# A change to a kernel

A Trainium2 kernel in raw Bass. Each change is traced through the code before it is run; then its result is given, and at the end why.

## The inputs

From the reference program:

~~~python
kernel_name = 'mk_xattn_ffn_d1_seqx_r2_94b504'
~~~

The reference program's inputs, by name, type and shape:

~~~text
x: float32 [32, 256, 512]
ctx_1024: float32 [32, 256, 512]
mask_BxS2_bf1: bool [32, 256]
mask_BxSxS2_bk0: bool [32, 256, 256]
L0_xattn_Wq: float32 [512, 512]
L0_xattn_Wk: float32 [512, 512]
L0_xattn_Wv: float32 [512, 512]
L0_xattn_Wo: float32 [512, 512]
L0_ffn_tile_sigs: float32 [8, 32]
L0_ffn_W: float32 [8, 512, 512]
L0_ffn_b: float32 [8, 512]
~~~

## The kernel

This version passes the check below. Parts that the changes do not touch are left out, as marked.

~~~python
from contextlib import ExitStack
import numpy as np
import concourse.bass as bass
from concourse import mybir
F32 = mybir.dt.float32
F32R = mybir.dt.float32r
I32 = mybir.dt.int32
U32 = mybir.dt.uint32
U8 = mybir.dt.uint8
ALU = mybir.AluOpType
ACT = mybir.ActivationFunctionType
AX = mybir.AxisListType
P = 128
# ... lines 14 to 20 left out
EPS = 1e-5
# ... lines 22 to 24 left out
NE, DP = 8, 32
# ... lines 26 to 29 left out
def wait_alone(eng, sem, value, passed):
    wait(eng, sem, value)
    if not isinstance(value, int):
        eng.sem_inc(passed, 1)
def wait(eng, sem, value):
    if isinstance(value, int) and value <= 0:
# ... lines 36 to 53 stand in the diff
    if name.startswith("PT"):
        return (0, 1)
# ... lines 56 to 63 stand in the diff
class Form:
    def __init__(self, nb, nbk, depth):
        self.nb, self.nbk, self.depth = nb, nbk, depth
        self.groups = B // nb
        self.c = 2 * nb
        self.slots = nb * nbk
        self.nt = self.slots // 2
        self.first_block = NBLKS - nbk
        c, nt, nbk = self.c, self.nt, self.nbk
        pt = lambda q: [f"PT{q}.{n}" for n in range(nbk)]
# ... lines 74 to 94 stand in the diff
    with top:
        def sb(name, shape, dt=F32, stack=top):
            return stack.enter_context(nc.sbuf_tensor(name, shape, dt))
        def sem(name):
            return top.enter_context(nc.semaphore(name))
        pS = top.enter_context(nc.psum_tensor("pS", [P, 2, 2 * 512], F32))
        pT = top.enter_context(nc.psum_tensor("pT", [P, 2, 512], F32))
        pA = top.enter_context(nc.psum_tensor("pA", [P, 2, 512], F32))
        ident = sb("ident", [P, P])
        neg_half = sb("neg_half", [P, 1])
# ... lines 105 to 147 left out
        pool_passed, dve_passed, sync_passed = sem("pool_passed"), sem("dve_passed"), sem("sync_passed")
# ... lines 149 to 153 left out
        with nc.Block() as block:
            @block.sync
            def _(sp):
                sp.dma_start(mask_early[:], mask[0:NBLKS - 1].rearrange("k p b q j -> p k (b q j)")).then_inc(mask_loaded, 16)
                sp.dma_start(ident[:], ident_d).then_inc(consts_loaded, 16)
                sp.dma_start(route[:], route_d).then_inc(consts_loaded, 16)
                sp.dma_start(pe_sb[:], pe_t).then_inc(consts_loaded, 16)
                sp.dma_start(sig[:], sigs_t).then_inc(consts_loaded, 16)
# ... lines 162 to 165 left out
            def _(pool):
                pool.memset(neg_half[:], -0.5).then_inc(half_set, 1)
                pool.wait_ge(half_set, 1)
            @block.scalar
            def _(act):
                for n, k in enumerate("qkvo"):
                    act.wait_ge(w_loaded[n], 16)
                    act.copy(w_hi[k][:].rearrange("p c n -> p (c n)"), w_raw[:, n, :]).then_inc(w_hi_ready, 1)
                act.wait_ge(w_hi_ready, 4)
            @block.vector
            def _(dve):
# ... lines 177 to 189 left out
                for h in range(2):
                    sc = pA[:, h, 0:NE]
# ... lines 192 to 231 left out
            def _(pe):
# ... lines 233 to 259 left out
        for f, tag in ((SHORT, "s"), (FULL, "f")):
            st = ExitStack()
            d = f.depth
            f.x_sb = sb(f"x_{tag}", [P, d, f.c, DM], F32, st)
            f.ctx_raw = sb(f"ctx_raw_{tag}", [P, f.slots, KC, BK], F32, st)
            f.ctx_hi = sb(f"ctx_hi_{tag}", [P, KC, f.slots, BK], F32R, st)
            f.ctx_lo = sb(f"ctx_lo_{tag}", [P, KC, f.slots, BK], F32R, st)
            f.mask_u8 = sb(f"mask_u8_{tag}", [P, f.c, f.nbk, BK], U8, st)
            f.pad_u8 = sb(f"pad_u8_{tag}", [P, f.c], U8, st)
            f.pad_big = sb(f"pad_big_{tag}", [P, f.c], F32, st)
# ... lines 270 to 276 stand in the diff
            f.qt = sb(f"qt_{tag}", [P, d, KC, f.c * P], F32, st)
            f.kd = sb(f"kd_{tag}", [P, d, f.slots, KC, HG * BK], F32, st)
            f.vd = sb(f"vd_{tag}", [P, d, f.slots, H // 2, 2 * DH], F32, st)
            f.s_sb = sb(f"s_{tag}", [P, d, f.nbk, H * BK], F32, st)
            f.row = sb(f"row_{tag}", [P, 2, 4, H], F32, st)
            f.pt = sb(f"pt_{tag}", [P, f.nbk, H // 2, P], F32, st)
# ... lines 283 to 291 left out
        mask_in = sem("mask_in")
        ctx_hi_ready = sem("ctx_hi_ready")
        ctx_lo_ready = sem("ctx_lo_ready")
        stat_ready = sem("stat_ready")
# ... lines 296 to 301 stand in the diff
        xt_done = sem("xt_done")
        k_done = sem("k_done")
        v_done = sem("v_done")
        q_done = sem("q_done")
# ... lines 306 to 313 left out
        pt_done = sem("pt_done")
# ... lines 315 to 319 left out
        t_drained = [sem(f"t_drained_{b}") for b in range(2)]
        a_drained = [sem(f"a_drained_{b}") for b in range(2)]
        y_stored = [sem(f"y_stored_{b}") for b in range(2)]
        def sync_part(sp, f):
            c = f.c
# ... lines 325 to 333 stand in the diff
            def load_ctx(g):
                b0 = first_batch(g)
                wait(sp, ctx_lo_ready, g)
                for b in range(f.nb):
                    for n in range(f.nbk):
                        sp.dma_start(f.ctx_raw[:, b * f.nbk + n, :, :],
                                     ctx_t[bass.ds(b0 + b, 1), f.first_block + n].rearrange("a p c k -> (a p) c k"))\
                            .then_inc(ctx_loaded, 16)
            def load_mask(g):
                b0 = first_batch(g)
                wait_alone(sp, bias_ready, g * c, sync_passed)
                for n in range(f.nbk):
                    sp.dma_start(f.mask_u8[:, :, n, :],
# ... lines 347 to 388 stand in the diff
            c = f.c
            for d in range(f.depth):
                pool.memset(f.kd[:, d], 0.0).then_inc(zeroed, 1)
                pool.memset(f.vd[:, d], 0.0).then_inc(zeroed, 1)
            def ctx_low(g):
                wait(pool, ctx_hi_ready, g + 1)
# ... lines 395 to 411 stand in the diff
                wait(pool, s_drained, (g + 1 - f.depth) * (c * f.nbk))
                wait_alone(pool, pad_ready, g + 1, pool_passed)
                for q in range(c):
                    pool.tensor_scalar(f.bias[:, d, q].rearrange("p n k -> p (n k)"),
# ... lines 416 to 440 stand in the diff
                    group(i)
        def scalar_part(act, f):
            c = f.c
            def ctx_high(g):
                act.wait_ge(ctx_loaded, 16 * f.slots * (g + 1))
                wait(act, v_done, f.nt * g)
                act.copy(f.ctx_hi[:].rearrange("p c s k -> p s c k"), f.ctx_raw[:]).then_inc(ctx_hi_ready, 1)
            def xt_high(g, q):
                act.wait_ge(xt_done, g * c + q + 1)
                act.copy(f.xt_hi[:, :, q * P:(q + 1) * P], pT[:, q % 2, :].rearrange("p (c n) -> p c n", c=KC))\
                    .then_inc(xt_hi_ready, 1)
            def k_copy(g, d):
                if isinstance(g, int) and g == 0:
                    act.wait_ge(zeroed, 2 * f.depth)
                for t in range(f.nt):
# ... lines 456 to 462 left out
                    ins.then_inc(a_drained[a_banks("K0")[0]], 1)
            def v_copy(g, d):
                for t in range(f.nt):
                    act.wait_ge(v_done, g * f.nt + t + 1)
                    src = pA[:, a_banks("V0")[0], :].rearrange("p (r e c) -> p r e c", r=H // 2, e=2)
                    for s in range(2):
                        for e in range(2):
                            ins = act.copy(f.vd[e * BK:(e + 1) * BK, d, 2 * t + s, :, e * DH:(e + 1) * DH],
                                           src[s * BK:(s + 1) * BK, :, e, :])
                    ins.then_inc(a_drained[a_banks("V0")[0]], 1)
            def q_copy(g, d, m):
                act.wait_ge(q_done, g * KC + m + 1)
                b = a_banks(f"Q{m}")[0]
                act.copy(f.qt[:, d, m, :], pA[:, b, 0:c * P]).then_inc(a_drained[b], 1)
            def exps(i, q):
                act.wait_ge(shifted, (i * c + q + 1) * f.nbk)
                t = f.s_sb[:, q % f.depth]
                act.activation(t, t, ACT.Exp, scale=-SCALE).then_inc(exp_ready, 1)
# ... lines 481 to 487 stand in the diff
                act.copy(f.ot_hi[:].rearrange("p c n -> p (c n)"), pT[:, q % 2, :]).then_inc(ot_hi_ready, 1)
# ... lines 489 to 548 stand in the diff
                        xt_high(i, q)
                    for m in range(KC):
                        q_copy(i, 0, m)
                    for q in range(c):
                        exps(i, q)
# ... lines 554 to 558 left out
        def vector_part(dve, f):
            c = f.c
            def moments(g, d, q):
                n = g * c + q
                dve.wait_ge(x_loaded[d][q], (16 // f.depth) * (g - d) + 16)
                dve.bn_stats(f.stat[:, q, :], f.x_sb[:, d, q, :]).then_inc(stat_ready, 1)
                wait(dve, xn_ready, n + 1 - c)
                wait_alone(dve, stat_ready, n + 1, dve_passed)
                dve.bn_aggr(f.mom[:, q, :], f.stat[:, q, :]).then_inc(mom_ready, 1)
            def xt_low(g, q):
                dve.wait_ge(xt_hi_ready, g * c + q + 1)
                t = slice(q * P, (q + 1) * P)
                dve.tensor_tensor(f.xt_lo[:, :, t], pT[:, q % 2, :].rearrange("p (c n) -> p c n", c=KC),
                                  f.xt_hi[:, :, t].bitcast(F32), ALU.subtract).then_inc(t_drained[q % 2], 2)
# ... lines 573 to 578 stand in the diff
                    ring = (q * f.nbk + k) % 2
                    dve.tensor_tensor(f.s_sb[:, q % f.depth, k, :].rearrange("p (h k) -> p h k", h=H),
                                      pS[:, ring, :].rearrange("p (h k) -> p h k", h=H),
                                      f.bias[:, d, q, k:k + 1, :].broadcast_to([P, H, BK]), ALU.add).then_inc(s_drained, 1)
                dve.wait_ge(s_drained, (n + 1) * f.nbk)
                t = f.s_sb[:, q % f.depth].rearrange("p n (h k) -> p h n k", h=H)
                dve.tensor_reduce(f.row[:, q % 2, 0, :], t, AX.XY, ALU.max).then_inc(max_ready, 1)
                dve.wait_ge(max_ready, n + 1)
                for k in range(f.nbk):
# ... lines 588 to 597 stand in the diff
                t = f.s_sb[:, q % f.depth].rearrange("p n (h k) -> p h n k", h=H)
                dve.tensor_reduce(f.row[:, q % 2, 1, :], t, AX.XY, ALU.add).then_inc(sum_ready, 1)
                dve.wait_ge(sum_ready, n + 1)
                dve.tensor_scalar(f.row[:, q % 2, 2, :], f.row[:, q % 2, 1, :], TINY, None, ALU.max).then_inc(floored, 1)
                dve.wait_ge(floored, n + 1)
                dve.reciprocal(f.row[:, q % 2, 3, :], f.row[:, q % 2, 2, :]).then_inc(inv_ready, 1)
            def o_scale(i, q):
# ... lines 605 to 608 left out
                wait(dve, ot_done, n)
                dve.tensor_tensor(f.o_sb[:].rearrange("p (h e) -> p h e", h=H),
                                  pA[:, b, :].rearrange("p (h e) -> p h e", h=H),
                                  f.row[:, q % 2, 3, :].unsqueeze(2).broadcast_to([P, H, DH]), ALU.mult)\
                    .then_inc(a_drained[b], 1)
            def ot_low(i, q):
                dve.wait_ge(ot_hi_ready, i * c + q + 1)
                dve.tensor_tensor(f.ot_lo[:].rearrange("p c n -> p (c n)"), pT[:, q % 2, :],
# ... lines 617 to 678 stand in the diff
                        moments(i, 0, q)
                    for q in range(c):
                        xt_low(i, q)
# ... lines 682 to 688 stand in the diff
                group(0)
                with dve.Fori(1, f.groups) as i:
                    group(i)
        def tensor_part(pe, f):
            c = f.c
            def t_free(kind, i, name, b):
                wait(pe, t_drained[b], f.t.before(kind, i, name, b))
            def a_free(kind, i, name):
                b = a_banks(name)[0]
                wait(pe, a_drained[b], f.a.before(kind, i, name, b))
                return b
            def a_copied(kind, i, name):
                b = a_banks(name)[0]
                pe.wait_ge(a_drained[b], f.a.after(kind, i, name, b))
# ... lines 703 to 706 left out
            def transpose_x(kind, i, g, q):
                b = q % 2
                pe.wait_ge(xn_ready, g * c + q + 1)
                t_free(kind, i, f"XT{q}", b)
                for k in range(KC):
                    mm = pe.transpose(pT[:, b, k * P:(k + 1) * P], f.xn[:, q, k * P:(k + 1) * P], ident[:])
                mm.then_inc(xt_done, 1)
            def project_k(kind, i, g):
# ... lines 715 to 725 left out
            def project_v(kind, i, g):
# ... lines 727 to 734 left out
            def project_q(kind, i, m):
                if m == 0:
                    for q in range(c):
                        if q >= c - 2:
                            pe.wait_ge(t_drained[q % 2], f.t.after(kind, i, f"XT{q}", q % 2))
# ... lines 740 to 744 left out
            def scores(kind, i, g, d, q):
                for n in range(f.nbk):
                    u = (g * c + q) * f.nbk + n
                    ring = (q * f.nbk + n) % 2
                    wait(pe, s_drained, u - 1)
# ... lines 750 to 757 left out
            def transpose_p(kind, i, q):
                pe.wait_ge(exp_ready, i * c + q + 1)
                for n in range(f.nbk):
# ... lines 761 to 765 left out
                    mm.then_inc(pt_done, 1)
            def weigh_v(kind, i, d, q):
# ... lines 768 to 770 left out
                for h in range(2):
                    pe.wait_ge(t_drained[h], f.t.after(kind, i, f"PT{q}.{f.nbk - 1}", h))
# ... lines 773 to 777 left out
            def transpose_o(kind, i, q):
                b = q % 2
                t_free(kind, i, f"OT{q}", b)
                v = a_banks(f"PV{q}")[0]
                pe.wait_ge(a_drained[v], f.a.after(kind, i, f"PV{q}", v))
# ... lines 783 to 791 stand in the diff
                mm.then_inc(op_done, 1)
            if f.depth == 2:
# ... lines 794 to 873 stand in the diff
                with eng.If(short == 1):
                    part(eng, SHORT)
                with eng.Else():
                    part(eng, FULL)
            @block.sync
            def _(sp):
                either(sp, sync_part)
            @block.gpsimd
            def _(pool):
                either(pool, gpsimd_part)
            @block.scalar
            def _(act):
                either(act, scalar_part)
            @block.vector
            def _(dve):
                either(dve, vector_part)
            @block.tensor
            def _(pe):
# ... lines 892 to 938 left out
        with nc.Block() as block:
            @block.sync
            def _(sp):
                sp.dma_start(bias_all[:].rearrange("p t n -> p (t n)"),
                             bf.rearrange("(a t) n -> a (t n)", a=1).broadcast_to([P, NE * DM])).then_inc(bias_loaded, 16)
                for t in range(NE):
                    wait(sp, wf_lo_ready, t - 1)
# ... lines 946 to 948 left out
            def _(pool):
                last_row = pool.to_reg(B * S - 1)
                def gather(j, r):
                    wait(pool, xb_ready, j + 1 - R)
                    pool.tensor_copy(g_row[:, r:r + 1], gather_rows[:, bass.ds(j, 1)]).then_inc(g_row_ready, 1)
                    wait_alone(pool, g_row_ready, j + 1, pool_passed)
                    pool.indirect_dma_start(xg[:, r, :], None, x1, bass.IndirectOffsetOnAxis(ap=g_row[:, r:r + 1], axis=0))\
                        .then_inc(gathered[r], 16)
                def rstd(j, r):
                    wait_alone(pool, mom2_ready, j + 1, pool_passed)
                    pool.tensor_scalar(rstd2[:, r, 0:1], mom2[:, r, 1:2], EPS, None, ALU.add).then_inc(var2_ready, 1)
                    pool.wait_ge(var2_ready, j + 1)
                    pool.tensor_tensor(rstd2[:, r, 1:2], rstd2[:, r, 0:1], neg_half[:], ALU.pow).then_inc(rstd2_ready, 1)
                def add_bias(j, r):
                    e = pool.value_load(expert_of[0:1, bass.ds(j, 1)], min_val=0, max_val=NE - 1)
                    pool.wait_ge(xn2_ready, j + 1)
                    wait(pool, y2_ready, j - 1)
# ... lines 966 to 968 left out
                def scatter(j, r):
                    pool.wait_ge(y2_ready, j + 1)
                    pool.tensor_copy(s_row[:, r:r + 1], scatter_rows[:, bass.ds(j, 1)]).then_inc(s_row_ready, 1)
                    wait_alone(pool, s_row_ready, j + 1, pool_passed)
# ... lines 973 to 991 left out
            def _(act):
                for t in range(NE):
                    act.wait_ge(wf_loaded[t % 2], 16 * (t // 2 + 1))
                    act.copy(wf_hi[:, t, :], wf_raw[:, t % 2, :]).then_inc(wf_hi_ready, 1)
                def body(j, r):
                    if is_block(j + 1):
                        act.wait_ge(x2t_done, j + 2)
                        wait(act, f_done, j)
# ... lines 1000 to 1002 left out
            def _(dve):
# ... lines 1004 to 1011 left out
                def normalise(j, r):
                    dve.wait_ge(rstd2_ready, j + 1)
                    wait(dve, x2t_done, j - 1)
                    dve.tensor_scalar(xn2[:, r % 2, :], xg[:, r, :], mom2[:, r, 0:1], rstd2[:, r, 1:2],
                                      ALU.subtract, ALU.mult).then_inc(xn2_ready, 1)
                def moments(j, r):
                    dve.wait_ge(gathered[r], (j - r) * (16 // R) + 16)
                    dve.bn_stats(stat2[:, r, :], xg[:, r, :]).then_inc(stat2_ready, 1)
                    wait_alone(dve, stat2_ready, j + 1, dve_passed)
                    dve.bn_aggr(mom2[:, r, :], stat2[:, r, :]).then_inc(mom2_ready, 1)
# ... lines 1022 to 1038 left out
            def _(pe):
# ... lines 1040 to 1073 left out
    before = (p[:, None] < p[None, :]).astype(np.float32)
# ... lines 1075 to 1112 left out
~~~

## The check

Each version is built for the chip and then run in the instruction-level simulator with its race detector on. The run must end, and the outputs must be finite and agree with the reference within bounds. A version can fail by a data race, a semaphore race, a deadlock, NaN or inf, wrong values, a read of memory that it has not written, or a refusal by the build. The simulator fills memory that was never written with NaN and refuses most reads of bytes that still belong to an earlier tile.

## Change 1, to the kernel above

~~~diff
--- before.py
+++ after.py
@@ -36,18 +36,20 @@
         return
     eng.wait_ge(sem, value)
 class Drains:
-    def __init__(self, prologue, step, last, bank_of, signals):
-        self.prologue, self.step, self.last = prologue, step, last
-        self.bank_of, self.signals = bank_of, signals
+    def __init__(self, lists, bank_of, signals):
+        self.lists, self.bank_of, self.signals = lists, bank_of, signals
     def uses(self, names, bank):
-        return sum(bank in self.bank_of(n) for n in names)
+        return self.signals * sum(bank in self.bank_of(n) for n in names)
     def before(self, kind, i, name, bank):
-        names = {"prologue": self.prologue, "step": self.step, "last": self.last}[kind]
-        here = self.uses(names[:names.index(name)], bank)
+        names = self.lists[kind]
+        first = self.uses(names[:names.index(name)], bank)
         if kind == "prologue":
-            return self.signals * here
-        first = self.uses(self.prologue, bank)
-        return i * (self.signals * self.uses(self.step, bank)) + self.signals * (first + here)
+            return first
+        first = first + self.uses(self.lists["prologue"], bank)
+        if kind == "zero":
+            return first
+        first = first + self.uses(self.lists["zero"], bank)
+        return (i - 1) * self.uses(self.lists["step"], bank) + first
     def after(self, kind, i, name, bank):
         return self.before(kind, i, name, bank) + self.signals
 def t_banks(name):
@@ -56,8 +58,8 @@
     if name.startswith(("XT", "OT")):
         return (int(name[2]) % 2,)
     return ()
-A_BANK = {"K": 0, "V": 0, "PV0": 1, "Q0": 1, "OP0": 0, "PV1": 1, "Q1": 0, "OP1": 1, "PV2": 0, "Q2": 1,
-          "OP2": 0, "PV3": 1, "Q3": 0, "OP3": 1}
+A_BANK = {"PV0": 0, "OP3": 1, "K": 0, "PV1": 1, "OP0": 0, "Q0": 1, "PV2": 0, "OP1": 1, "Q1": 0, "Q2": 1,
+          "Q3": 0, "PV3": 1, "OP2": 0, "V": 1, "OP3z": 1}
 def a_banks(name):
     key = name[0] if name[0] in "KV" else name
     return (A_BANK[key],) if key in A_BANK else ()
@@ -74,21 +76,35 @@
         sc = lambda q: [f"S{q}.{n}" for n in range(nbk)]
         kt, vt = [f"K{t}" for t in range(nt)], [f"V{t}" for t in range(nt)]
         if depth == 2:
-            self.prologue = kt + ["XT0", "XT1"] + vt + ["XT2", "XT3", "Q0", "Q1", "Q2", "Q3"] + sc(0)
-            self.step = (sc(1) + pt(0) + kt + ["XT0", "XT1", "PV0"] + vt + ["XT2", "XT3"] + sc(2)
-                         + ["Q0", "OT0"] + pt(1) + ["OP0", "PV1"] + sc(3)
-                         + ["Q1", "OT1"] + pt(2) + ["OP1", "PV2", "Q2", "OT2"] + pt(3)
-                         + ["OP2", "PV3", "Q3", "OT3"] + sc(0) + ["OP3"])
-            self.last = (sc(1) + pt(0) + ["PV0"] + sc(2) + ["OT0"] + pt(1) + ["OP0", "PV1"] + sc(3)
-                         + ["OT1"] + pt(2) + ["OP1", "PV2", "OT2"] + pt(3) + ["OP2", "PV3", "OT3", "OP3"])
+            lists = {"prologue": kt + ["XT0", "XT1", "XT2", "XT3", "Q0", "Q1", "Q2", "Q3"] + sc(0) + vt}
+            for kind in ("zero", "step", "last"):
+                nxt = kind != "last"
+                o3 = ["OP3"] if kind != "zero" else []
+                lists[kind] = (
+                    pt(0) + sc(1) + (["XT0", "XT1"] if nxt else []) + ["PV0"] + o3 + ["OT0"] + (kt if nxt else [])
+                    + pt(1) + sc(2) + (["XT2"] if nxt else []) + ["PV1"] + (["XT3"] if nxt else []) + ["OP0", "OT1"]
+                    + (["Q0"] if nxt else [])
+                    + pt(2) + sc(3) + ["PV2", "OP1", "OT2"] + (["Q1", "Q2"] if nxt else [])
+                    + pt(3) + (["Q3"] + sc(0) if nxt else []) + ["PV3", "OP2", "OT3"] + (vt if nxt else ["OP3z"]))
         else:
-            self.prologue = []
-            self.step = kt + vt + ["XT0", "XT1", "Q0", "Q1", "Q2", "Q3"]
+            names = kt + vt + ["XT0", "XT1", "Q0", "Q1", "Q2", "Q3"]
             for q in range(c):
-                self.step += sc(q) + pt(q) + [f"PV{q}", f"OT{q}", f"OP{q}"]
-            self.last = self.step
-        self.t = Drains(self.prologue, self.step, self.last, t_banks, 2)
-        self.a = Drains(self.prologue, self.step, self.last, a_banks, 1)
+                names += sc(q) + pt(q) + [f"PV{q}", f"OT{q}", f"OP{q}"]
+            lists = {"prologue": [], "zero": names, "step": names, "last": names}
+        self.t = Drains(lists, t_banks, 2)
+        self.a = Drains(lists, a_banks, 1)
+    def kind(self, i):
+        if isinstance(i, int) and i in (0, self.groups - 1):
+            return "zero" if i == 0 else "last"
+        return "step"
+    def output_at(self, i, q):
+        if q < 3:
+            return i, f"OP{q}"
+        return (i, "OP3z") if isinstance(i, int) and i == self.groups - 1 else (i + 1, "OP3")
+    def output_read(self, i, q):
+        at, name = self.output_at(i, q)
+        b = a_banks(name)[0]
+        return b, self.a.after(self.kind(at), at, name, b)
 def kernel_program(nc, x, ctx_t, mask, pad, wq, wk, wv, wo, sigs_t, wf, bf, ident_d, route_d, pe_t, out):
     x1 = nc.dram_tensor("x1_scratch", (B * S, DM), F32, kind="Internal").ap()
     top = ExitStack()
@@ -270,7 +286,7 @@
             f.bias = sb(f"bias_{tag}", [P, d, f.c, f.nbk, BK], F32, st)
             f.stat = sb(f"stat_{tag}", [P, f.c, 6], F32, st)
             f.mom = sb(f"mom_{tag}", [P, f.c, 2], F32, st)
-            f.rstd = sb(f"rstd_{tag}", [P, f.c, 2], F32, st)
+            f.rstd = sb(f"rstd_{tag}", [P, f.c, 3], F32, st)
             f.xn = sb(f"xn_{tag}", [P, f.c, DM], F32, st)
             f.xt_hi = sb(f"xt_hi_{tag}", [P, KC, f.c * P], F32R, st)
             f.xt_lo = sb(f"xt_lo_{tag}", [P, KC, f.c * P], F32R, st)
@@ -296,6 +312,7 @@
         mom_ready = sem("mom_ready")
         var_ready = sem("var_ready")
         rstd_ready = sem("rstd_ready")
+        shift_ready = sem("shift_ready")
         xn_ready = sem("xn_ready")
         pad_ready = sem("pad_ready")
         bias_ready = sem("bias_ready")
@@ -325,9 +342,8 @@
             def load_x(g, d, q):
                 row = sp.snap(g * (c * P) + q * P) if not isinstance(g, int) else g * c * P + q * P
                 if not (isinstance(g, int) and g < f.depth):
-                    i = g - f.depth
-                    name = f"OP{q}"
-                    wait(sp, a_drained[a_banks(name)[0]], f.a.after("step", i, name, a_banks(name)[0]))
+                    b, count = f.output_read(g - f.depth, q)
+                    wait(sp, a_drained[b], count)
                 sp.dma_start(f.x_sb[:, d, q, :], x[bass.ds(row, P), :]).then_inc(x_loaded[d][q], 16)
             def first_batch(g):
                 return g * f.nb if isinstance(g, int) else sp.snap(g * f.nb)
@@ -347,42 +363,53 @@
                                  mask[f.first_block + n, :, bass.ds(b0, f.nb)].rearrange("p b q k -> p (b q) k"))\
                         .then_inc(mask_in, 16)
                 sp.dma_start(f.pad_u8[:], pad[:, bass.ds(b0, f.nb)].rearrange("p b q -> p (b q)")).then_inc(mask_in, 16)
-            def store_y(kind, i, q):
-                name = f"OP{q}"
-                b = a_banks(name)[0]
+            def store_y(i, q):
+                b, count = f.output_read(i, q)
                 row = sp.snap(i * (c * P) + q * P) if not isinstance(i, int) else i * c * P + q * P
-                wait(sp, a_drained[b], f.a.after(kind, i, name, b))
+                wait(sp, a_drained[b], count)
                 sp.dma_start(x1[bass.ds(row, P), :], f.y_sb[:, q % 2, :]).then_inc(y_stored[q % 2], 16)
-            def loads(g, d):
-                load_ctx(g)
-                load_mask(g)
+            def step(i, d, ahead=True, last=False):
+                if not (isinstance(i, int) and i == 0):
+                    store_y(i - 1, 3)
+                    if not last:
+                        load_x(i + 1, 1 - d, 3)
+                if ahead:
+                    load_ctx(i + 2)
+                for q in range(3):
+                    store_y(i, q)
+                    if ahead:
+                        load_x(i + 2, d, q)
+                    if ahead and q == 0:
+                        load_mask(i + 2)
+                if last:
+                    store_y(i, 3)
+            if f.depth == 2:
+                load_ctx(0)
                 for q in range(c):
-                    load_x(g, d, q)
-            def step(kind, i, d, ahead):
-                g = i + f.depth
-                if ahead:
-                    load_ctx(g)
-                    load_mask(g)
+                    load_x(0, 0, q)
+                load_mask(0)
                 for q in range(c):
-                    store_y(kind, i, q)
-                    if ahead:
-                        load_x(g, d, q)
-            if f.depth == 2:
-                loads(0, 0)
-                loads(1, 1)
-                step("step", 0, 0, True)
-                step("step", 1, 1, True)
+                    load_x(1, 1, q)
+                load_ctx(1)
+                load_mask(1)
+                step(0, 0)
+                step(1, 1)
                 with sp.Fori(1, f.groups // 2 - 1) as j:
-                    step("step", 2 * j, 0, True)
-                    step("step", 2 * j + 1, 1, True)
-                step("step", f.groups - 2, 0, False)
-                step("last", f.groups - 1, 1, False)
+                    step(2 * j, 0)
+                    step(2 * j + 1, 1)
+                step(f.groups - 2, 0, ahead=False)
+                step(f.groups - 1, 1, ahead=False, last=True)
             else:
-                loads(0, 0)
-                step("step", 0, 0, True)
-                with sp.Fori(1, f.groups - 1) as i:
-                    step("step", i, 0, True)
-                step("last", f.groups - 1, 0, False)
+                def group(i):
+                    load_ctx(i)
+                    load_mask(i)
+                    for q in range(c):
+                        load_x(i, 0, q)
+                    for q in range(c):
+                        store_y(i, q)
+                group(0)
+                with sp.Fori(1, f.groups) as i:
+                    group(i)
             for b in range(2):
                 sp.wait_ge(y_stored[b], 16 * f.groups * c // 2)
         def gpsimd_part(pool, f):
@@ -395,17 +422,15 @@
                 pool.tensor_tensor(f.ctx_lo[:].rearrange("p c s k -> p s c k"), f.ctx_raw[:],
                                    f.ctx_hi[:].bitcast(F32).rearrange("p c s k -> p s c k"), ALU.subtract)\
                     .then_inc(ctx_lo_ready, 1)
-            def normalise(g, d):
-                for q in range(c):
-                    n = g * c + q
-                    wait_alone(pool, mom_ready, n + 1, pool_passed)
-                    pool.tensor_scalar(f.rstd[:, q, 0:1], f.mom[:, q, 1:2], EPS, None, ALU.add).then_inc(var_ready, 1)
-                    pool.wait_ge(var_ready, n + 1)
-                    pool.tensor_tensor(f.rstd[:, q, 1:2], f.rstd[:, q, 0:1], neg_half[:], ALU.pow).then_inc(rstd_ready, 1)
-                    wait(pool, xt_done, n + 1 - c)
-                    wait_alone(pool, rstd_ready, n + 1, pool_passed)
-                    pool.tensor_scalar(f.xn[:, q, :], f.x_sb[:, d, q, :], f.mom[:, q, 0:1], f.rstd[:, q, 1:2],
-                                       ALU.subtract, ALU.mult).then_inc(xn_ready, 1)
+            def rstd(g, q):
+                n = g * c + q
+                wait_alone(pool, mom_ready, n + 1, pool_passed)
+                pool.tensor_scalar(f.rstd[:, q, 0:1], f.mom[:, q, 1:2], EPS, None, ALU.add).then_inc(var_ready, 1)
+                pool.wait_ge(var_ready, n + 1)
+                pool.tensor_tensor(f.rstd[:, q, 1:2], f.rstd[:, q, 0:1], neg_half[:], ALU.pow).then_inc(rstd_ready, 1)
+                wait_alone(pool, rstd_ready, n + 1, pool_passed)
+                pool.scalar_tensor_tensor(f.rstd[:, q, 2:3], f.mom[:, q, 0:1], -1.0, f.rstd[:, q, 1:2],
+                                          ALU.mult, ALU.mult).then_inc(shift_ready, 1)
             def mask_bias(g, d):
                 wait_alone(pool, mask_in, 16 * (f.nbk + 1) * (g + 1), pool_passed)
                 pool.tensor_scalar(f.pad_big[:], f.pad_u8[:], BIG, None, ALU.mult).then_inc(pad_ready, 1)
@@ -416,25 +441,33 @@
                                        f.mask_u8[:, q].rearrange("p n k -> p (n k)"),
                                        f.pad_big[:, q:q + 1], -BIG, ALU.mult, ALU.add).then_inc(bias_ready, 1)
             if f.depth == 2:
+                def step(i, d, nxt=True, ahead=True):
+                    g = i + 1
+                    if nxt:
+                        ctx_low(g)
+                        rstd(g, 2)
+                        rstd(g, 3)
+                        mask_bias(g, 1 - d)
+                    if ahead:
+                        rstd(g + 1, 0)
+                        rstd(g + 1, 1)
                 ctx_low(0)
-                normalise(0, 0)
+                for q in range(c):
+                    rstd(0, q)
                 mask_bias(0, 0)
-                ctx_low(1)
-                def step(i, d, ctx_next):
-                    normalise(i + 1, 1 - d)
-                    mask_bias(i + 1, 1 - d)
-                    if ctx_next:
-                        ctx_low(i + 2)
-                step(0, 0, True)
-                step(1, 1, True)
+                rstd(1, 0)
+                rstd(1, 1)
+                step(0, 0)
+                step(1, 1)
                 with pool.Fori(1, f.groups // 2 - 1) as j:
-                    step(2 * j, 0, True)
-                    step(2 * j + 1, 1, True)
-                step(f.groups - 2, 0, False)
+                    step(2 * j, 0)
+                    step(2 * j + 1, 1)
+                step(f.groups - 2, 0, ahead=False)
             else:
                 def group(i):
                     ctx_low(i)
-                    normalise(i, 0)
+                    for q in range(c):
+                        rstd(i, q)
                     mask_bias(i, 0)
                 group(0)
                 with pool.Fori(1, f.groups) as i:
@@ -481,7 +514,15 @@
             def pt_copy(i, q):
                 for n in range(f.nbk):
                     act.wait_ge(pt_done, (i * c + q) * f.nbk + n + 1)
-                    act.copy(f.pt[:, n, 0:4, :].rearrange("p r n -> p (r n)"), pT[:, 0, :]).then_inc(t_drained[0], 2)
+                    for b in range(2):
+                        act.copy(f.pt[:, n, 4 * b:4 * b + 4, :].rearrange("p r n -> p (r n)"), pT[:, b, :])\
+                            .then_inc(t_drained[b], 2)
+            def normalise(g, d, q):
+                n = g * c + q
+                wait(act, shift_ready, n + 1)
+                wait(act, xt_done, n + 1 - c)
+                act.activation(f.xn[:, q, :], f.x_sb[:, d, q, :], ACT.Identity, bias=f.rstd[:, q, 2:3],
+                               scale=f.rstd[:, q, 1:2]).then_inc(xn_ready, 1)
             def ot_high(i, q):
                 act.wait_ge(ot_done, i * c + q + 1)
                 wait(act, op_done, i * c + q)
@@ -489,60 +530,70 @@
             if f.depth == 2:
                 def first():
                     ctx_high(0)
+                    for q in range(c):
+                        normalise(0, 0, q)
                     k_copy(0, 0)
-                    xt_high(0, 0)
-                    xt_high(0, 1)
-                    v_copy(0, 0)
-                    ctx_high(1)
-                    xt_high(0, 2)
-                    xt_high(0, 3)
+                    for q in range(c):
+                        xt_high(0, q)
+                    normalise(1, 1, 0)
+                    normalise(1, 1, 1)
                     for m in range(KC):
                         q_copy(0, 0, m)
                     exps(0, 0)
-                def step(i, d, nxt, ctx_next):
+                    v_copy(0, 0)
+                def step(i, d, nxt=True, ahead=True):
                     g, e = i + 1, 1 - d
                     pt_copy(i, 0)
                     if nxt:
-                        k_copy(g, e)
-                    if nxt:
+                        ctx_high(g)
                         xt_high(g, 0)
                         xt_high(g, 1)
                     exps(i, 1)
                     if nxt:
-                        v_copy(g, e)
+                        normalise(g, e, 2)
+                    ot_high(i, 0)
+                    if nxt:
+                        k_copy(g, e)
+                    pt_copy(i, 1)
+                    if nxt:
+                        normalise(g, e, 3)
                         xt_high(g, 2)
                         xt_high(g, 3)
-                        if ctx_next:
-                            ctx_high(i + 2)
+                    exps(i, 2)
+                    ot_high(i, 1)
+                    if nxt:
                         q_copy(g, e, 0)
-                    ot_high(i, 0)
-                    exps(i, 2)
-                    pt_copy(i, 1)
+                    pt_copy(i, 2)
+                    exps(i, 3)
+                    ot_high(i, 2)
                     if nxt:
                         q_copy(g, e, 1)
-                    ot_high(i, 1)
-                    exps(i, 3)
-                    pt_copy(i, 2)
+                    if ahead:
+                        normalise(g + 1, d, 0)
                     if nxt:
                         q_copy(g, e, 2)
-                    ot_high(i, 2)
                     pt_copy(i, 3)
                     if nxt:
                         q_copy(g, e, 3)
+                        exps(g, 0)
                     ot_high(i, 3)
-                    if nxt:
-                        exps(g, 0)
+                    if ahead:
+                        normalise(g + 1, d, 1)
+                    if nxt:
+                        v_copy(g, e)
                 first()
-                step(0, 0, True, True)
-                step(1, 1, True, True)
+                step(0, 0)
+                step(1, 1)
                 with act.Fori(1, f.groups // 2 - 1) as j:
-                    step(2 * j, 0, True, True)
-                    step(2 * j + 1, 1, True, True)
-                step(f.groups - 2, 0, True, False)
-                step(f.groups - 1, 1, False, False)
+                    step(2 * j, 0)
+                    step(2 * j + 1, 1)
+                step(f.groups - 2, 0, ahead=False)
+                step(f.groups - 1, 1, nxt=False, ahead=False)
             else:
                 def group(i):
                     ctx_high(i)
+                    for q in range(c):
+                        normalise(i, 0, q)
                     k_copy(i, 0)
                     v_copy(i, 0)
                     for q in range(c):
@@ -573,6 +624,7 @@
             def mask_scores(i, d, q):
                 n = i * c + q
                 dve.wait_ge(bias_ready, n + 1)
+                wait(dve, pt_done, (n + 1 - f.depth) * f.nbk)
                 for k in range(f.nbk):
                     u = n * f.nbk + k
                     dve.wait_ge(s_done, u + 1)
@@ -588,10 +640,6 @@
                     t = f.s_sb[:, q % f.depth, k, :].rearrange("p (h k) -> p h k", h=H)
                     dve.scalar_tensor_tensor(t, f.row[:, q % 2, 0, :].unsqueeze(2).broadcast_to([P, H, BK]), FLOOR, t,
                                              ALU.max, ALU.subtract).then_inc(shifted, 1)
-            def pt_copy(i, q):
-                for n in range(f.nbk):
-                    dve.wait_ge(pt_done, (i * c + q) * f.nbk + n + 1)
-                    dve.tensor_copy(f.pt[:, n, 4:8, :].rearrange("p r n -> p (r n)"), pT[:, 1, :]).then_inc(t_drained[1], 2)
             def row_sums(i, q):
                 n = i * c + q
                 dve.wait_ge(exp_ready, n + 1)
@@ -617,62 +665,64 @@
                                   f.ot_hi[:].rearrange("p c n -> p (c n)").bitcast(F32), ALU.subtract)\
                     .then_inc(t_drained[q % 2], 2)
             def residual(i, d, q):
-                b = a_banks(f"OP{q}")[0]
+                b, _ = f.output_read(i, q)
                 dve.wait_ge(op_done, i * c + q + 1)
                 wait(dve, y_stored[q % 2], 16 * (i * (c // 2) + q // 2))
                 dve.tensor_tensor(f.y_sb[:, q % 2, :], pA[:, b, :], f.x_sb[:, d, q, :], ALU.add).then_inc(a_drained[b], 1)
             if f.depth == 2:
-                def first():
-                    for q in range(c):
-                        moments(0, 0, q)
-                    for q in range(c):
-                        xt_low(0, q)
-                    mask_scores(0, 0, 0)
-                def step(i, d, nxt):
+                def step(i, d, nxt=True, ahead=True):
                     g, e = i + 1, 1 - d
-                    if nxt:
-                        for q in range(3):
-                            moments(g, e, q)
-                    pt_copy(i, 0)
+                    row_sums(i, 0)
                     mask_scores(i, d, 1)
-                    if nxt:
-                        moments(g, e, 3)
+                    o_scale(i, 0)
+                    if nxt:
                         xt_low(g, 0)
                         xt_low(g, 1)
-                    row_sums(i, 0)
-                    o_scale(i, 0)
+                    if not (isinstance(i, int) and i == 0):
+                        residual(i - 1, e, 3)
+                    ot_low(i, 0)
+                    if nxt:
+                        moments(g, e, 2)
+                    row_sums(i, 1)
+                    if nxt:
+                        moments(g, e, 3)
+                    mask_scores(i, d, 2)
+                    o_scale(i, 1)
                     if nxt:
                         xt_low(g, 2)
                         xt_low(g, 3)
-                    mask_scores(i, d, 2)
-                    ot_low(i, 0)
-                    pt_copy(i, 1)
                     residual(i, d, 0)
-                    row_sums(i, 1)
-                    o_scale(i, 1)
+                    ot_low(i, 1)
+                    row_sums(i, 2)
                     mask_scores(i, d, 3)
-                    ot_low(i, 1)
-                    pt_copy(i, 2)
+                    o_scale(i, 2)
                     residual(i, d, 1)
-                    row_sums(i, 2)
-                    o_scale(i, 2)
                     ot_low(i, 2)
-                    pt_copy(i, 3)
+                    if ahead:
+                        moments(g + 1, d, 0)
+                    row_sums(i, 3)
+                    if nxt:
+                        mask_scores(g, e, 0)
+                    o_scale(i, 3)
                     residual(i, d, 2)
-                    row_sums(i, 3)
-                    o_scale(i, 3)
                     ot_low(i, 3)
-                    if nxt:
-                        mask_scores(g, e, 0)
-                    residual(i, d, 3)
-                first()
-                step(0, 0, True)
-                step(1, 1, True)
+                    if ahead:
+                        moments(g + 1, d, 1)
+                for q in range(c):
+                    moments(0, 0, q)
+                moments(1, 1, 0)
+                moments(1, 1, 1)
+                for q in range(c):
+                    xt_low(0, q)
+                mask_scores(0, 0, 0)
+                step(0, 0)
+                step(1, 1)
                 with dve.Fori(1, f.groups // 2 - 1) as j:
-                    step(2 * j, 0, True)
-                    step(2 * j + 1, 1, True)
-                step(f.groups - 2, 0, True)
-                step(f.groups - 1, 1, False)
+                    step(2 * j, 0)
+                    step(2 * j + 1, 1)
+                step(f.groups - 2, 0, ahead=False)
+                step(f.groups - 1, 1, nxt=False, ahead=False)
+                residual(f.groups - 1, 1, 3)
             else:
                 def group(i):
                     for q in range(c):
@@ -682,7 +732,6 @@
                     for q in range(c):
                         mask_scores(i, 0, q)
                         row_sums(i, q)
-                        pt_copy(i, q)
                         o_scale(i, q)
                         ot_low(i, q)
                         residual(i, 0, q)
@@ -783,9 +832,10 @@
                 for k in range(KC):
                     mm = pe.transpose(pT[:, b, k * P:(k + 1) * P], f.o_sb[:, k * P:(k + 1) * P], ident[:])
                 mm.then_inc(ot_done, 1)
-            def project_o(kind, i, q):
-                b = a_free(kind, i, f"OP{q}")
-                pe.wait_ge(t_drained[q % 2], f.t.after(kind, i, f"OT{q}", q % 2))
+            def project_o(i, q):
+                at, name = f.output_at(i, q)
+                b = a_free(f.kind(at), at, name)
+                pe.wait_ge(t_drained[q % 2], f.t.after(f.kind(i), i, f"OT{q}", q % 2))
                 for k in range(KC):
                     mm = three(pA[:, b, :], (f.ot_hi[:, k, :], f.ot_lo[:, k, :]), (w_hi["o"][:, k, :], w_lo["o"][:, k, :]),
                                k, k == KC - 1)
@@ -794,80 +844,81 @@
                 def first():
                     k = "prologue"
                     project_k(k, 0, 0)
-                    transpose_x(k, 0, 0, 0)
-                    transpose_x(k, 0, 0, 1)
-                    project_v(k, 0, 0)
-                    transpose_x(k, 0, 0, 2)
-                    transpose_x(k, 0, 0, 3)
+                    for q in range(c):
+                        transpose_x(k, 0, 0, q)
                     for m in range(KC):
                         project_q(k, 0, m)
                     scores(k, 0, 0, 0, 0)
-                def step(k, i, d):
-                    nxt = k == "step"
+                    project_v(k, 0, 0)
+                def step(i, d):
+                    k = f.kind(i)
+                    nxt = k != "last"
                     g, e = i + 1, 1 - d
+                    transpose_p(k, i, 0)
                     scores(k, i, i, d, 1)
-                    transpose_p(k, i, 0)
-                    if nxt:
-                        project_k(k, i, g)
+                    if nxt:
                         transpose_x(k, i, g, 0)
                         transpose_x(k, i, g, 1)
                     weigh_v(k, i, d, 0)
+                    if k != "zero":
+                        project_o(i - 1, 3)
+                    transpose_o(k, i, 0)
+                    if nxt:
+                        project_k(k, i, g)
+                    transpose_p(k, i, 1)
+                    scores(k, i, i, d, 2)
+                    if nxt:
+                        transpose_x(k, i, g, 2)
+                    weigh_v(k, i, d, 1)
+                    if nxt:
+                        transpose_x(k, i, g, 3)
+                    project_o(i, 0)
+                    transpose_o(k, i, 1)
+                    if nxt:
+                        project_q(k, i, 0)
+                    transpose_p(k, i, 2)
+                    scores(k, i, i, d, 3)
+                    weigh_v(k, i, d, 2)
+                    project_o(i, 1)
+                    transpose_o(k, i, 2)
+                    if nxt:
+                        project_q(k, i, 1)
+                        project_q(k, i, 2)
+                    transpose_p(k, i, 3)
+                    if nxt:
+                        project_q(k, i, 3)
+                        scores(k, i, g, e, 0)
+                    weigh_v(k, i, d, 3)
+                    project_o(i, 2)
+                    transpose_o(k, i, 3)
                     if nxt:
                         project_v(k, i, g)
-                        transpose_x(k, i, g, 2)
-                        transpose_x(k, i, g, 3)
-                    scores(k, i, i, d, 2)
-                    if nxt:
-                        project_q(k, i, 0)
-                    transpose_o(k, i, 0)
-                    transpose_p(k, i, 1)
-                    project_o(k, i, 0)
-                    weigh_v(k, i, d, 1)
-                    scores(k, i, i, d, 3)
-                    if nxt:
-                        project_q(k, i, 1)
-                    transpose_o(k, i, 1)
-                    transpose_p(k, i, 2)
-                    project_o(k, i, 1)
-                    weigh_v(k, i, d, 2)
-                    if nxt:
-                        project_q(k, i, 2)
-                    transpose_o(k, i, 2)
-                    transpose_p(k, i, 3)
-                    project_o(k, i, 2)
-                    weigh_v(k, i, d, 3)
-                    if nxt:
-                        project_q(k, i, 3)
-                    transpose_o(k, i, 3)
-                    if nxt:
-                        scores(k, i, g, e, 0)
-                    project_o(k, i, 3)
                 first()
-                step("step", 0, 0)
-                step("step", 1, 1)
+                step(0, 0)
+                step(1, 1)
                 with pe.Fori(1, f.groups // 2 - 1) as j:
-                    step("step", 2 * j, 0)
-                    step("step", 2 * j + 1, 1)
-                step("step", f.groups - 2, 0)
-                step("last", f.groups - 1, 1)
+                    step(2 * j, 0)
+                    step(2 * j + 1, 1)
+                step(f.groups - 2, 0)
+                step(f.groups - 1, 1)
+                project_o(f.groups - 1, 3)
             else:
-                def group(i):
-                    k = "step"
-                    project_k(k, i, i)
-                    project_v(k, i, i)
-                    for q in range(c):
-                        transpose_x(k, i, i, q)
+                def group(i, kind):
+                    project_k(kind, i, i)
+                    project_v(kind, i, i)
+                    for q in range(c):
+                        transpose_x(kind, i, i, q)
                     for m in range(KC):
-                        project_q(k, i, m)
-                    for q in range(c):
-                        scores(k, i, i, 0, q)
-                        transpose_p(k, i, q)
-                        weigh_v(k, i, 0, q)
-                        transpose_o(k, i, q)
-                        project_o(k, i, q)
-                group(0)
+                        project_q(kind, i, m)
+                    for q in range(c):
+                        scores(kind, i, i, 0, q)
+                        transpose_p(kind, i, q)
+                        weigh_v(kind, i, 0, q)
+                        transpose_o(kind, i, q)
+                        project_o(i, q)
+                group(0, "zero")
                 with pe.Fori(1, f.groups) as i:
-                    group(i)
+                    group(i, "step")
         with nc.Block() as block:
             def either(eng, part):
                 short = eng.value_load(short_flag[0:1, 0:1], min_val=0, max_val=1)
~~~

### Trace

1. Inventory, in diff order.
 - `Drains` takes a dictionary of lists (prologue, zero, step, last); counts on `t_drained` and `a_drained` change.
 - `A_BANK` is remapped over the two `pA` banks: V moves to bank 1, and `OP3z` is added.
 - `Form` gets new depth-2 lists, `kind`, `output_at` and `output_read`.
 - `rstd` widens from 2 to 3 columns per q; semaphore `shift_ready` is new.
 - Sync: loads and stores are reordered; the store of q=3 slides into the next step.
 - GpSimd: `normalise` becomes `rstd`, which adds a `scalar_tensor_tensor` into column 2.
 - Scalar: `pt_copy` drains both `pT` banks, `normalise` arrives as an Identity activation, and the step is reordered.
 - Vector: `pt_copy` is gone, `mask_scores` gains a wait on `pt_done`, and the step is reordered.
 - Tensor: `project_o` uses `output_at`, and the step is reordered.

2. Do the lists match the tensor queue? The prologue list is K, XT0-3, Q0-3, S0, V, and `first()` issues project_k, four transposes, four project_q, scores, project_v. The step list runs PT0, S1, XT0, XT1, PV0, OP3, OT0, K, PT1, S2, XT2, PV1, XT3, OP0, OT1, Q0, PT2, S3, PV2, OP1, OT2, Q1, Q2, PT3, Q3, S0, PV3, OP2, OT3, V. The tensor `step` issues the same sequence. In the zero kind OP3 is absent, matched by `if k != "zero":`. In the last kind `OP3z` follows OT3, matched by `project_o(f.groups - 1, 3)`.

3. Is the count formula right at the ends? For i=0 it gives prologue plus position. For i=1 it gives 0·step + prologue + zero. For the last group, i-1 whole steps lie between zero and last, as the formula has it. In the depth-1 form zero and step are one list, so even `load_x(1, ...)`, which reads group 0 under kind "step", gets (-1)·U + U + position, the correct number.

4. Is `vd` copied before `weigh_v(i, 0)`? V is now on bank 1 and PV0 on bank 0, so PV0's bank wait does not cover V. `weigh_v` waits `t_drained[h]` after PT0, and scalar `pt_copy(i, 0)` follows `v_copy` of the previous step. The Trainium skill's PSUM page calls the ScalarE queue strict FIFO, so the PT0 drain stands behind the V copies. That replaces the implied bank order.

5. Is `s_sb` safe after `pt_copy` left the vector engine? Its wait on `pt_done` went with it. The new `wait(dve, pt_done, (n + 1 - f.depth) * f.nbk)` asks, for n=2 and depth 2, for the transposes of q=0. Slot q % 2 is therefore free when rewritten.

6. Are the new `rstd` columns ordered? `scalar_tensor_tensor` reads `mom` column 0 and `rstd` column 1 after `wait_alone(pool, rstd_ready, n + 1, ...)`; all operands are in SBUF. For the next group, `bn_aggr` waits `xn_ready` at n+1-c before raising `mom_ready`, so column 2 is rewritten only after the earlier normalise. The Trainium skill does not say whether GpSimd takes this instruction; no refusal follows from what is printed.

7. Who feeds each `normalise`? Scalar waits `shift_ready` at n+1. Before step 0 the vector engine does moments (0,0) to (0,3), (1,0) and (1,1), so pool can raise `shift_ready` to 4+2 = 6. The scalar `first()` uses exactly those six. Everything through `exps(0, 0)` and `v_copy(0, 0)` can complete on these inputs.

8. Step 0 on scalar, SHORT form (c=4, i=0, g=1, e=1): `pt_copy(0, 0)`, `ctx_high(1)`, `xt_high(1, 0)`, `xt_high(1, 1)`, `exps(0, 1)`, then `normalise(1, 1, 2)`, and only then `ot_high(0, 0)`. For that normalise n = 1·4+2 = 6, and `wait(act, shift_ready, n + 1)` asks for 7. Can the seventh increment arrive?

9. It comes from pool `rstd(1, 2)`, first in `step(0, 0)` after `ctx_low(1)`. It waits `mom_ready` at 7. `mom_ready` stands at 6 after the preamble, and the seventh is vector `moments(1, 1, 2)`.

10. Step 0 on vector: `row_sums(0, 0)`, `mask_scores(0, 0, 1)`, `o_scale(0, 0)`, `xt_low(1, 0)`, `xt_low(1, 1)`, no residual since i is 0, `ot_low(0, 0)`, then `moments(1, 1, 2)`. `ot_low(0, 0)` opens with `dve.wait_ge(ot_hi_ready, i * c + q + 1)`, which asks for 1.

11. Who raises `ot_hi_ready` to 1? Only `ot_high(0, 0)` on scalar, which sits behind `normalise(1, 1, 2)` in the same in-order stream. The cycle is closed: scalar normalise → pool rstd → vector moments → vector `ot_low` → scalar `ot_high`, queued behind scalar normalise. No increment from elsewhere enters these semaphores; `shift_ready` is raised only by `rstd`, `mom_ready` only by `moments`.

12. Could an earlier load or a skipped branch break it? `nxt` is True in step 0, so both calls are issued. Moving data faster does not help, because x group 1 is already loaded ahead by `load_x(1, 1, q)`. The waits are integers 7, 7 and 1, all positive, so `wait` does not skip them.

13. Remaining places. `normalise(g, e, 3)` also precedes `ot_high(i, 1)`, while vector `moments(g, e, 3)` precedes `ot_low(i, 1)`; that order is consistent. `normalise(g + 1, d, 0)` follows `ot_high(i, 2)`, after which `ot_low(i, 2)` and `moments(g + 1, d, 0)` can run; also consistent. Only the q=2 pair crosses.

14. Does the depth-1 form share it? There all four `moments` precede the rest and all four `rstd` precede `mask_bias`, so it has no such crossing. Which form runs hangs on `short_flag`, whose computation is left out. The SHORT form is the two-deep pipelined one that this change reworks throughout.

15. Weighing. The counts, banks and buffer reuse traced above hold. The q=2 crossing stops the SHORT path in its first step on every schedule: scalar waits `shift_ready` ≥ 7 while vector waits `ot_hi_ready` ≥ 1. The forecast is a hang, met before any output is complete; the residual doubt is whether the check's inputs take the SHORT branch.

Verdict before the run: it deadlocks (chance of passing: 4 in 100).

### Result

The version was refused by the build.

~~~text
ValueError: I-682: Engine Pool is invalid for TensorScalarPtr instruction. Must be DVE. A scalar_tensor_tensor runs only on the Vector engine (DVE), and the compiler refuses the program. Use nc.vector.scalar_tensor_tensor
  line 934, in _: either(pool, gpsimd_part)
  line 926, in either: part(eng, SHORT)
  line 456, in gpsimd_part: rstd(0, q)
  line 432, in rstd: pool.scalar_tensor_tensor(f.rstd[:, q, 2:3], f.mom[:, q, 0:1], -1.0, f.rstd[:, q, 1:2],
~~~

## Trying a fix

The message refuses `pool.scalar_tensor_tensor` in `rstd`, reached from `rstd(0, q)` under SHORT: Pool is invalid for TensorScalarPtr, which must be on DVE. Step 6 of the trace passed over this instruction. Change 1 added it to form -mean * rstd for the Identity bias. A repair can give column 2 the same product on Pool; `tensor_scalar` with a per-partition scalar and an immediate does so, a form that `mask_bias` already uses there. Moving the work to the Vector engine would need new waits. The refusal also hides the cycle of steps 8 to 11: scalar `normalise(1, 1, 2)` needs `shift_ready` 7, while `moments(1, 1, 2)` stands behind `ot_low(0, 0)`, which needs the later `ot_high(0, 0)`. The moments have to precede `ot_low(i, 0)`.

~~~diff
--- before.py
+++ after.py
@@ -430,6 +430,6 @@
                 pool.tensor_tensor(f.rstd[:, q, 1:2], f.rstd[:, q, 0:1], neg_half[:], ALU.pow).then_inc(rstd_ready, 1)
                 wait_alone(pool, rstd_ready, n + 1, pool_passed)
-                pool.scalar_tensor_tensor(f.rstd[:, q, 2:3], f.mom[:, q, 0:1], -1.0, f.rstd[:, q, 1:2],
-                                          ALU.mult, ALU.mult).then_inc(shift_ready, 1)
+                pool.tensor_scalar(f.rstd[:, q, 2:3], f.mom[:, q, 0:1], f.rstd[:, q, 1:2], -1.0,
+                                   ALU.mult, ALU.mult).then_inc(shift_ready, 1)
             def mask_bias(g, d):
                 wait_alone(pool, mask_in, 16 * (f.nbk + 1) * (g + 1), pool_passed)
@@ -681,7 +681,7 @@
                     if not (isinstance(i, int) and i == 0):
                         residual(i - 1, e, 3)
+                    if nxt:
+                        moments(g, e, 2)
                     ot_low(i, 0)
-                    if nxt:
-                        moments(g, e, 2)
                     row_sums(i, 1)
                     if nxt:
~~~

Pool already runs `tensor_scalar` with a `[P, 1]` scalar and an immediate, so the build should accept it, and the product is unchanged. With the moments first, `shift_ready` reaches 7 before `ot_high(0, 0)` is needed; the other q pairs keep consistent orders. Semaphore totals and space stay the same. The remaining risk is a race or missing wait in the reordered steps, above all for `vd`, `stat` or `s_sb`, that the refusal hid. A pass is somewhat more likely than not. Chance of passing: 64 in 100.

The patched version passed the check.

The pass confirms that Pool accepts the `tensor_scalar` form and that both hunks together meet the check; the patched version was not run on a chip. The patch cures the refusal and keeps the shift on Pool. No run tested the reorder alone, so it is supported by the code, not proven. It puts `ot_low(i, 0)` behind the moments; `ot_high(i, 0)` could instead precede `normalise(g, e, 2)`, so "The moments have to precede `ot_low(i, 0)`" is too strong. "Step 6 of the trace passed over this instruction" is false: step 6 names it but draws no refusal.

## Why change 1 failed

The deciding rule is the message's: a `scalar_tensor_tensor` runs only on the Vector engine. Operands, shapes and semaphores play no part. Before the change, Pool's printed arithmetic there used only `tensor_scalar` and `tensor_tensor`, and `mask_scores` issued its `scalar_tensor_tensor` from `dve`.

The wait cycle that this build never reached has its own rule: work queued on an in-order engine must not stand ahead of the instruction on which its own input depends.

On a chip. The build refuses this version, so no program exists and nothing reaches a chip.

The trace in hindsight. Step 6 went wrong in its last sentence, which took the lack of a printed refusal for permission. The printed code gave a clue, not a proof: the existing `scalar_tensor_tensor` sits on `dve`, while Pool's printed arithmetic uses `tensor_scalar` and `tensor_tensor`. The new engine and instruction pair needed its own check.

Steps 8 to 11 found a second fault that the code supports. The failing version never ran, because the build refuses first, so no run showed the hang. The patched version lacks the cycle: `moments(g, e, 2)` now precedes `ot_low(i, 0)`.

Step 4 needs a gloss. V and PV0 were on different banks before the change too (0 and 1), so PV0's own bank wait did not count V's drains then either. An implied order came from other users of V's bank: `project_o` for OP0, on bank 0, followed V in each step that projects V, and its wait counted V's drains before the next PV0. Part of `weigh_v` is left out, so the printed lines do not show every wait in front of it.

Step 14 miscounts. The depth-1 list names only XT0 and XT1, and `transpose_x` looks up `XT{q}` for each q below c, so c is 2 in that form and there are two `moments` and two `rstd` calls per group, not four. Its finding that the form has no such crossing stands.

Step 15 and the verdict forecast a hang at run time, and step 15 left only the choice of branch in doubt. The trace-back shows `part(eng, SHORT)` being built whatever the inputs are, so the question that decided was the one on which step 6 had seen no obstacle.

To carry over. When a change puts an instruction on an engine that the passing code does not use it on, check that the builder accepts that pair before tracing waits. Here `scalar_tensor_tensor` is accepted only on the Vector engine, by the message.
